# Start-up schedule of the first two token tiles: x loads, splits, low-rank steps and base products on all engines

A Trainium2 kernel in raw Bass, reviewed for correctness before it was run.

## The reference

~~~python
import numpy as np
import jax
import jax.numpy as jnp
def _softmax(x, axis=-1):
    return jax.nn.softmax(x, axis=axis)
def _gelu(x):
    return jax.nn.gelu(x, approximate=True)
def _silu(x):
    return jax.nn.silu(x)
def _sigmoid(x):
    return jax.nn.sigmoid(x)
def _layernorm(x, axis=-1, eps=1e-05):
    m = jnp.mean(x, axis=axis, keepdims=True)
    v = jnp.var(x, axis=axis, keepdims=True)
    return (x - m) / jnp.sqrt(v + eps)
def _scatter_add(tgt, idx, src, axis=0):
    return tgt.at[idx].add(src)
def _segment_sum(src, seg, n):
    return jax.ops.segment_sum(src, seg, n)
kernel_name = 'mk_adaln_ffn_d2_seqx_r8_6ceeff'
def setup_inputs(seed: int=0):
    np.random.seed(seed)
    _w = jnp.asarray
    def _rec_inputs():
        import jax
        import jax.numpy as jnp
        _rk = jax.random.key(seed)
        x = -0.000125 + 0.9999 * jax.random.normal(jax.random.fold_in(_rk, 1), (128, 32, 512), jnp.float32)
        _lenS = 32 - jax.random.randint(jax.random.fold_in(_rk, 7), (128,), 0, max(1, 32 // 4) + 1, jnp.int32)
        _lenS2 = 32 - jax.random.randint(jax.random.fold_in(_rk, 8), (128,), 0, max(1, 32 // 4) + 1, jnp.int32)
        itok_B_0_23 = jax.random.randint(jax.random.fold_in(_rk, 11), (128,), 0, 24, jnp.int32)
        itok_B_0_7 = jax.random.randint(jax.random.fold_in(_rk, 12), (128,), 0, 8, jnp.int32)
        return (x, itok_B_0_23, itok_B_0_7)
    x, itok_B_0_23, itok_B_0_7 = _rec_inputs()
    def _L0_cond_setup():
        import jax, jax.numpy as jnp
        import numpy as np
        R = 16
        ALPHA = 32
        SCALING = ALPHA / R
        SLOTS = 32
        IN_F = 512
        OUT_F = 512
        B, T = (8, 128)
        key = jax.random.key(seed)
        k1, k2, k3, k4, k5, k6 = jax.random.split(key, 6)
        x = jax.random.normal(k1, (B, T, IN_F), dtype=jnp.float32)
        adapter_mapping = jax.random.randint(k2, (B,), 0, SLOTS, dtype=jnp.int32)
        W = jax.random.normal(k3, (OUT_F, IN_F), dtype=jnp.float32) * 0.02
        b = jax.random.normal(k4, (OUT_F,), dtype=jnp.float32) * 0.02
        lora_As = jax.random.normal(k5, (SLOTS, IN_F, R), dtype=jnp.float32) * 0.02
        lora_Bs = jax.random.normal(k6, (SLOTS, R, OUT_F), dtype=jnp.float32) * 0.02
        return {'x': x, 'adapter_mapping': adapter_mapping, 'W': W, 'b': b, 'lora_As': lora_As, 'lora_Bs': lora_Bs}
    _L0_cond_all = _L0_cond_setup()
    _L0_cond_in = {k: v for k, v in _L0_cond_all.items() if k in ('W', 'b', 'lora_As', 'lora_Bs')}
    del _L0_cond_all
    def _L0_ffn_setup():
        import jax, jax.numpy as jnp
        import numpy as np
        D_MODEL = 512
        D_FF = 1376
        key = jax.random.key(seed)
        k1, k2, k3, k4 = jax.random.split(key, 4)
        x = jax.random.normal(k1, (2, 256, D_MODEL), dtype=jnp.float32)
        W_gate = jax.random.normal(k2, (D_FF, D_MODEL), dtype=jnp.float32) * D_MODEL ** (-0.5)
        W_up = jax.random.normal(k3, (D_FF, D_MODEL), dtype=jnp.float32) * D_MODEL ** (-0.5)
        W_down = jax.random.normal(k4, (D_MODEL, D_FF), dtype=jnp.float32) * D_FF ** (-0.5)
        return {'x': x, 'W_gate': W_gate, 'W_up': W_up, 'W_down': W_down}
    _L0_ffn_all = _L0_ffn_setup()
    _L0_ffn_in = {k: v for k, v in _L0_ffn_all.items() if k in ('W_gate', 'W_up', 'W_down')}
    del _L0_ffn_all
    def _L1_cond_setup():
        import jax, jax.numpy as jnp
        import numpy as np
        TOP_K = 2
        LANG_BIAS = 5.0
        SCALING = 32.0 / 16.0
        LANGUAGE_PAD_ID = -1
        key = jax.random.key(seed)
        ks = jax.random.split(key, 6)
        B, T, D, O, E, R = (4, 256, 512, 512, 8, 16)
        x = jax.random.normal(ks[0], (B, T, D), dtype=jnp.float32)
        language_ids = jax.random.randint(ks[1], (B,), 0, E).astype(jnp.int64)
        W = jax.random.normal(ks[2], (O, D), dtype=jnp.float32) * (1.0 / np.sqrt(D))
        Wr = jax.random.normal(ks[3], (E, D), dtype=jnp.float32) * (1.0 / np.sqrt(D))
        A = jax.random.normal(ks[4], (E, R, D), dtype=jnp.float32) * (1.0 / np.sqrt(D))
        Bm = jax.random.normal(ks[5], (O, R), dtype=jnp.float32) * 0.0
        Bm = jnp.broadcast_to(Bm, (E, O, R)) + jax.random.normal(ks[5], (E, O, R), dtype=jnp.float32) * 0.02
        return {'x': x, 'language_ids': language_ids, 'W': W, 'Wr': Wr, 'A': A, 'B': Bm}
    _L1_cond_all = _L1_cond_setup()
    _L1_cond_in = {k: v for k, v in _L1_cond_all.items() if k in ('W', 'Wr', 'A', 'B')}
    del _L1_cond_all
    def _L1_ffn_setup():
        import jax, jax.numpy as jnp
        import numpy as np
        R = 16
        NUM_EXPERTS = 8
        TOP_K = 2
        LORA_ALPHA = 32
        SCALING = LORA_ALPHA / R
        key = jax.random.key(seed)
        ks = jax.random.split(key, 6)
        d_in, d_out = (512, 512)
        x = jax.random.normal(ks[0], (4, 256, d_in), dtype=jnp.float32)
        W_base = jax.random.normal(ks[1], (d_out, d_in), dtype=jnp.float32) * 0.02
        b_base = jax.random.normal(ks[2], (d_out,), dtype=jnp.float32) * 0.02
        W_router = jax.random.normal(ks[3], (NUM_EXPERTS, d_in), dtype=jnp.float32) * 0.01
        A = jax.random.normal(ks[4], (NUM_EXPERTS, R, d_in), dtype=jnp.float32) * 0.02
        B = jax.random.normal(ks[5], (NUM_EXPERTS, d_out, R), dtype=jnp.float32) * 0.02
        return {'x': x, 'W_base': W_base, 'b_base': b_base, 'W_router': W_router, 'A': A, 'B': B}
    _L1_ffn_all = _L1_ffn_setup()
    _L1_ffn_in = {k: v for k, v in _L1_ffn_all.items() if k in ('W_base', 'b_base', 'W_router', 'A', 'B')}
    del _L1_ffn_all
    return {'x': x, 'itok_B_0_23': itok_B_0_23, 'itok_B_0_7': itok_B_0_7, 'L0_cond_W': _L0_cond_in['W'], 'L0_cond_b': _L0_cond_in['b'], 'L0_cond_lora_As': _L0_cond_in['lora_As'], 'L0_cond_lora_Bs': _L0_cond_in['lora_Bs'], 'L0_ffn_W_gate': _L0_ffn_in['W_gate'], 'L0_ffn_W_up': _L0_ffn_in['W_up'], 'L0_ffn_W_down': _L0_ffn_in['W_down'], 'L1_cond_W': _L1_cond_in['W'], 'L1_cond_Wr': _L1_cond_in['Wr'], 'L1_cond_A': _L1_cond_in['A'], 'L1_cond_B': _L1_cond_in['B'], 'L1_ffn_W_base': _L1_ffn_in['W_base'], 'L1_ffn_b_base': _L1_ffn_in['b_base'], 'L1_ffn_W_router': _L1_ffn_in['W_router'], 'L1_ffn_A': _L1_ffn_in['A'], 'L1_ffn_B': _L1_ffn_in['B']}
def reference(x, itok_B_0_23, itok_B_0_7, L0_cond_W, L0_cond_b, L0_cond_lora_As, L0_cond_lora_Bs, L0_ffn_W_gate, L0_ffn_W_up, L0_ffn_W_down, L1_cond_W, L1_cond_Wr, L1_cond_A, L1_cond_B, L1_ffn_W_base, L1_ffn_b_base, L1_ffn_W_router, L1_ffn_A, L1_ffn_B):
    import jax
    import jax.numpy as jnp
    def _L0_cond_ref(x, adapter_mapping, W, b, lora_As, lora_Bs):
        import jax, jax.numpy as jnp
        import numpy as np
        R = 16
        ALPHA = 32
        SCALING = ALPHA / R
        SLOTS = 32
        IN_F = 512
        OUT_F = 512
        B, T = (8, 128)
        base_out = jnp.einsum('bti,oi->bto', x, W) + b
        A = lora_As[adapter_mapping]
        Bm = lora_Bs[adapter_mapping]
        lora_h = jnp.einsum('bti,bir->btr', x, A)
        lora_out = jnp.einsum('btr,bro->bto', lora_h, Bm)
        return base_out + lora_out * SCALING
    def _L0_ffn_ref(x, W_gate, W_up, W_down):
        import jax, jax.numpy as jnp
        import numpy as np
        D_MODEL = 512
        D_FF = 1376
        out_shape = x.shape[:-1] + (W_down.shape[0],)
        xf = x.reshape(-1, x.shape[-1])
        up = jnp.einsum('td,fd->tf', xf, W_up)
        gate = jax.nn.silu(jnp.einsum('td,fd->tf', xf, W_gate))
        h = gate * up
        y = jnp.einsum('tf,df->td', h, W_down)
        return y.reshape(out_shape)
    def _L1_cond_ref(x, language_ids, W, Wr, A, B):
        import jax, jax.numpy as jnp
        import numpy as np
        TOP_K = 2
        LANG_BIAS = 5.0
        SCALING = 32.0 / 16.0
        LANGUAGE_PAD_ID = -1
        base = jnp.einsum('btd,od->bto', x, W)
        E = Wr.shape[0]
        logits = jnp.einsum('btd,ed->bte', x.astype(jnp.float32), Wr.astype(jnp.float32))
        expert_targets = language_ids
        valid = expert_targets >= 0
        tgt = jnp.where(valid, expert_targets, 0)
        bias = jax.nn.one_hot(tgt, E, dtype=logits.dtype) * LANG_BIAS
        bias = jnp.where(valid[:, None], bias, 0.0)
        logits = logits + bias[:, None, :]
        topw, topi = jax.lax.top_k(logits, TOP_K)
        weights = jax.nn.softmax(topw, axis=-1)
        gates = jnp.sum(jax.nn.one_hot(topi, E, dtype=weights.dtype) * weights[..., None], axis=-2)
        gates = gates.astype(x.dtype)
        h = jnp.einsum('btd,erd->bter', x, A)
        lora_out = jnp.einsum('bter,bte,eor->bto', h, gates, B)
        return base + SCALING * lora_out
    def _L1_ffn_ref(x, W_base, b_base, W_router, A, B):
        import jax, jax.numpy as jnp
        import numpy as np
        R = 16
        NUM_EXPERTS = 8
        TOP_K = 2
        LORA_ALPHA = 32
        SCALING = LORA_ALPHA / R
        orig_shape = x.shape
        d_in = x.shape[-1]
        x_flat = x.reshape(-1, d_in)
        logits = x_flat @ W_router.T
        probs = jax.nn.softmax(logits, axis=-1)
        topk_probs, topk_idx = jax.lax.top_k(probs, TOP_K)
        topk_probs = topk_probs / jnp.sum(topk_probs, axis=-1, keepdims=True)
        onehot = jax.nn.one_hot(topk_idx, NUM_EXPERTS, dtype=x.dtype)
        combine = jnp.einsum('nk,nke->ne', topk_probs, onehot)
        h = jnp.einsum('nd,erd->ner', x_flat, A)
        hw = h * combine[:, :, None]
        expert_out = jnp.einsum('ner,eor->no', hw, B) * SCALING
        base_out = x_flat @ W_base.T + b_base
        out = base_out + expert_out
        return out.reshape(*orig_shape[:-1], W_base.shape[0])
    x = x + _L0_ffn_ref(_L0_cond_ref(x, itok_B_0_23, L0_cond_W, L0_cond_b, L0_cond_lora_As, L0_cond_lora_Bs), L0_ffn_W_gate, L0_ffn_W_up, L0_ffn_W_down)
    x = x + _L1_ffn_ref(_L1_cond_ref(x, itok_B_0_7, L1_cond_W, L1_cond_Wr, L1_cond_A, L1_cond_B), L1_ffn_W_base, L1_ffn_b_base, L1_ffn_W_router, L1_ffn_A, L1_ffn_B)
    return x
_drawn_inputs = setup_inputs
def setup_inputs(seed=0):
    import zlib
    import numpy as np
    out = dict(_drawn_inputs(seed))
    spreads = {}
    factors = {'L0_cond_b': 7.897, 'L1_cond_Wr': 7.347, 'L1_ffn_b_base': 3.152}
    for name, (base, spread) in spreads.items():
        noise = np.random.default_rng([zlib.crc32(name.encode()), seed]).standard_normal(out[name].shape)
        drawn = base * np.exp(spread * noise) if base else spread * noise
        out[name] = jnp.asarray(drawn.astype(out[name].dtype))
    for name, factor in factors.items():
        out[name] = (out[name] * factor).astype(out[name].dtype)
    return out
~~~

## The kernel before

This version passed the check below.

Parts that the change does not touch are left out, as marked.

~~~python
import concourse.bass as bass
from concourse import mybir
F32 = mybir.dt.float32
F32R = mybir.dt.float32r
I32 = mybir.dt.int32
ALU = mybir.AluOpType
ACT = mybir.ActivationFunctionType
AXX = mybir.AxisListType.X
P = 128
TOK = 512
LANG_BIAS = 5.0
SCALING = 2.0
DMA = 16
def plain(ap):
    return ap.bitcast(F32)
def build(nc, x, slots, slot_list, langs, w0, b0, a_cols, b_rows, w_gate, w_up, w_down, wb1, rhs2, ra1, b2t, b1, out):
    NT, _, KC, _ = x.shape
    D = KC * P
    NF = w_gate.shape[0]
    NP = NF // 2
    NS = NT // 2
    n_batch = slots.shape[0] * slots.shape[1]
    SEQ = NT * TOK // n_batch
    R = 16
    GB = P // R
    GT = GB * SEQ
    NG = TOK // GT
    E = P // R
    LH = E + E * R
    TC = TOK // P
# ... lines 31 to 39 left out
    W = 4
    ROW = TOK * W
    N_W = 12
    N_OP = 8
# ... lines 44 to 156 left out
    HALF = 2 * ROW
# ... lines 158 to 221 left out
    bank_rows = nc.alloc_psum_tensor("bank", [P, 8, TOK], F32)
# ... lines 223 to 225 left out
    c_dram = nc.dram_tensor("c_scratch", [NT, KC, P, TOK], F32, kind="Internal").ap()
    t_dram = nc.dram_tensor("t_scratch", [NS, 4, 2, P, TOK], F32, kind="Internal").ap()
    x2_dram = nc.dram_tensor("x2_scratch", [NT, KC, P, TOK], F32, kind="Internal").ap()
    wgu_dram = nc.dram_tensor("wgu_scratch", [NF, 8, P, 4 * P], F32, kind="Internal").ap()
    wd_dram = nc.dram_tensor("wd_scratch", [(NP + 1) // 2, 8, P, 2, 4 * P], F32, kind="Internal").ap()
    ws_dram = nc.dram_tensor("ws_scratch", [P, 2, 4 * P], F32, kind="Internal").ap()
# ... lines 232 to 271 left out
    out11_done, out12_done, out21_done, out22_done = (sem(f"out{n}_done") for n in (11, 12, 21, 22))
    x_hi, x_lo = sem("x_hi"), sem("x_lo")
    l_hi, l_lo = sem("l_hi"), sem("l_lo")
    w0_hi_done, w0_lo_done = sem("w0_hi_done"), sem("w0_lo_done")
    ab_hi_done, a_lo_done, b_lo_done = sem("ab_hi_done"), sem("a_lo_done"), sem("b_lo_done")
    h_turned_done = sem("h_turned_done")
# ... lines 278 to 285 left out
    hg1t_done, hgt_hi_done = sem("hg1t_done"), sem("hgt_hi_done")
    def nth(t, m=KC - 1):
        return t * KC + m + 1
    KEPT = (3, 4)
    TILE_AT = list(range(2, 2 + KEPT[0])) + [0, 1] + list(range(2 + KEPT[0], NT))
# ... lines 291 to 320 left out
        return ring[ring_bank_at[ring_at[use]]]
    def ring_full(*use):
        return ring_at[use] + 1
    def ring_freed(*use):
        return freed_at[ring_at[use]]
    hgt_turn = {use[1:3]: n + 1 for n, use in enumerate([u for u in l_ring if u[0] == "th"])}
    routers = [(0, 0), (0, 1)]
    for u in range(NS):
        routers += [(1, 2 * u), (1, 2 * u + 1)]
        if u + 1 < NS:
            routers += [(0, 2 * u + 2), (0, 2 * u + 3)]
    router_turn = {r: n + 1 for n, r in enumerate(routers)}
    IDENT, MASK, LATER, EXPERT = 3, 6, 8, 9
    ZEROS, ROWS = 1, 5
    def x_parts(t):
        return [[[0], [1], [2, 3]], [[0], [1], [2], [3]]][t] if t < 2 else [[0, 1], [2, 3]]
    def x_n(t, k=KC - 1):
        return 2 * k + t + 1 if t < 2 else nth(t, k)
    def c_banks(t):
        return [ring[0], ring[1], ring[2], acc[0]] if t == 1 else acc
    def base_order(t):
        return (1, 2, 3, 0) if t > 1 else (0, 1, 2, 3)
    def close_order(t):
        return (0, 1, 2, 3) if t < 2 else (1, 2, 3, 0) if t < NT - 1 else (0, 2, 1, 3)
    def c_turn(t, m):
        return KC * t + close_order(t).index(m) + 1
    def x_ready(t, k):
        first = next(ks[0] for ks in x_parts(t) if k in ks)
        return x_in[t % 2][first], DMA * len([r for r in range(t % 2, t + 1, 2) for ks in x_parts(r) if ks[0] == first])
    W_ORDER = [1, 2, 4, 5, 6, 7, 3]
    n_groups = (NP + 1) // 2
    d_steps = [(g, i) for g in range(n_groups) for i in W_ORDER] + [("s", b) for b in range(2)]
    d_turn = {st: n for n, st in enumerate(d_steps)}
    N_D, N_EARLY = len(d_steps), len(W_ORDER) * (n_groups - 1)
# ... lines 355 to 363 left out
    ORDER = [1, 7, 6, 2, 5, 4, 3]
# ... lines 365 to 369 left out
    N_SLOT = len(slot_order)
    slot_at = {use: n for n, use in enumerate(slot_order)}
    N_G = 7 * NF
    LEAD = 10
# ... lines 374 to 377 left out
    D_ORDER = ORDER
# ... lines 379 to 382 left out
    C_ORDER = [1, 2, 3, 7, 5, 6, 4]
# ... lines 384 to 399 left out
    L_MARKS = [1, 7, 6, 5, 3, "c11", "c21", "c22", "c12"]
    def l_turn(u, mp):
        return 2 * u + mp
    def l_mark(u, mp, what):
        return nth(NT - 1) + len(L_MARKS) * l_turn(u, mp) + L_MARKS.index(what) + 1
    def gate_turn(n):
        return NF * NS + n + 1
    def x2_turn(u, n):
        return DMA * (len([t for t in range(u % 2, NT, 2) for ks in x_parts(t) if ks[0] == n]) + u // 2 + 1)
    def xs_split(u, j, h):
        return 4 * u + 2 * j + h + 1
# ... lines 411 to 414 left out
    S_SPLITS = [3, 1, 2, 4]
    PIECES = 4
    def l_place(u, i):
        (hi, hi2), (lo, lo2) = xs_hi[u % 2], xs_lo[u % 2]
        if i in (2, 3, 4):
            return t_hi[i][:, :, :], t_lo[i][:, :, :], t_raw[i][:, :, :]
        return hi2[:, 0:2, :], lo2[:, 0:2, :], xs_raw[u % 2][1][:, 0:2, :]
    HB, HR = GB // 2, P // 2
# ... lines 423 to 445 left out
    def g_views(n):
# ... lines 447 to 449 left out
        src = {1: wg_raw[r][:, 0:2, :], 2: wg_raw[r][:, 2:4, :], 4: wu_raw[r][:, 2:4, :],
               5: sums[0], 6: sums[1], 7: sums[2], 3: sums[3]}[i]
        hi, lo = (wring[n % N_W][:, half:half + 2 * P].rearrange("p (q c) -> p q c", q=2) for half in (0, 2 * P))
        return hi, lo, src[:, :, :]
    def d_views(n):
        g, i = d_steps[n]
# ... lines 456 to 465 left out
    S_OF = {5: 1, 6: 2, 7: 3, 3: 4}
    CUT = 3 * P
    def eye_at(i):
        if i == KC:
            return None, None
        return ("left", i * P) if (i + 1) * P <= CUT else ("right", i * P - CUT)
    fold_parts = [("wb1", i) for i in range(KC + 1)] + [("rhs2", k) for k in range(KC)]
    FOLD_BEHIND = dict(zip((20, 21, 25, 27, 28, 29, 30, 31, 33), fold_parts))
    def fold_views(which, i):
        if which == "wb1":
            return wb1_sb[:, i, :], m2_hi[:, i, :], m2_lo[:, i, :]
        return rhs2_sb[:, i, :], rhs2_hi[:, i, :], rhs2_lo[:, i, :]
    COP_BEHIND = dict(zip((11, 13, 14, 15, 16, 19, 20, 27, 28, 29, 30, 31, 32, 33), range(len(cop_order))))
    def sync_program(e):
        def load_x(t, ks):
            if ks[0] == 0 and t >= 2:
                e.wait_ge(x_lo, x_n(t - 2))
            part = slice(ks[0], ks[-1] + 1)
            e.dma_start(x_raw[t % 2][:, part, :], x[TILE_AT[t]][:, part, :]).then_inc(x_in[t % 2][ks[0]], DMA)
        def load_gate_up(j):
            if j >= 2:
                e.wait_ge(g_lo_done, 7 * (j - 1))
                e.wait_ge(gs_done, 4 * (j - 1))
            elif j == 0:
                e.wait_ge(x_lo, nth(NT - 2))
            e.dma_start(wg_raw[j % 2][:, :, :], w_gate[j]).then_inc(wg_in[j % 2], DMA)
            e.dma_start(wu_raw[j % 2][:, :, :], w_up[j]).then_inc(wu_in[j % 2], DMA)
        def store_gate_up(n):
            j, i = divmod(n, 7)
            e.wait_ge(g_lo_done, n + 1)
            e.dma_start(wgu_dram[j, ORDER[i]], plain(wring[n % N_W][:, :])).then_inc(w_moved[n % N_W], DMA)
        def load_c(s, q):
# ... lines 498 to 624 left out
                e.wait_ge(pe_slot, NS * N_SLOT)
            else:
                e.wait_ge(pe_acc, l_mark(u - 1, 1, {3: 7, 2: 6, 4: 3}[i]))
            e.dma_start(l_place(u, i)[2], t_dram[u, i - 1].rearrange("k p f -> p k f")).then_inc(t_in[i], DMA)
        def store_out(u, mp):
            n = l_turn(u, mp)
            for r, j, m, ready, value in (
                    (0, 0, mp, l_closed, 2 * n + 1), (2, 0, 2 + mp, gc21_done, gate_turn(n)),
                    (3, 1, 2 + mp, gc22_done, gate_turn(n)), (1, 1, mp, l_closed, 2 * n + 2)):
                e.wait_ge(ready, value)
                e.dma_start(out[2 * u + j, m], res[r][:, :]).then_inc(out_done[r], DMA)
        for ks in x_parts(0):
            load_x(0, ks)
            part = slice(ks[0], ks[-1] + 1)
            e.dma_start(w0_raw[:, part, :], w0[:, part, :]).then_inc(w0_in[ks[0]], DMA)
            if ks[0] < 2:
                load_x(1, ks)
        e.dma_start(a_table[:, :, :], a_cols).then_inc(a_table_in, DMA)
        for ks in x_parts(1)[2:]:
            load_x(1, ks)
        for t in range(NT):
            if t == 0:
                for ks in x_parts(2):
                    load_x(2, ks)
            if 1 <= t < NT - 3:
                for ks in x_parts(t + 3):
                    load_x(t + 3, ks)
            if t == NT - 3:
                for g in range(2):
                    load_gate_up(g)
            if t == 0:
                e.wait_ge(b_in, NG * DMA * 2)
                for ks in x_parts(3):
                    load_x(3, ks)
            if t == 0:
                load_down(0)
# ... lines 661 to 709 left out
    def pool_program(e):
# ... lines 711 to 838 left out
        for t in range(NT):
            for m in close_order(t):
                if t not in KEPT:
                    e.wait_ge(c_closed, c_turn(t, m))
# ... lines 843 to 882 left out
    def act_program(e):
        def split_x(t, ks=range(KC)):
            for k in ks:
                e.wait_ge(*x_ready(t, k))
                if k == 0 and t >= 2:
                    e.wait_ge(pe_acc, nth(t - 2))
                e.activation(xa_hi[t % 2][:, k, :], x_raw[t % 2][:, k, :], ACT.Copy).then_inc(x_hi, 1)
        def split_w0(k):
            e.wait_ge(w0_in[min(k, 2)], DMA)
            e.activation(w0_hi[:, k, :], w0_raw[:, k, :], ACT.Copy).then_inc(w0_hi_done, 1)
        def turn_a(t, gs=range(NG)):
            for g in gs:
                e.wait_ge(a_picked, GB * (NG * t + g + 1))
# ... lines 896 to 899 left out
        def turn_b(t):
            for g in range(NG):
                e.wait_ge(b_in, NG * DMA * (t + 1))
                if t > 1:
                    e.wait_ge(pe_acc, nth(t - 2))
                e.activation(b_hi[t % 2][:, g, :], b_raw[g][:, :], ACT.Copy).then_inc(ab_hi_done, 1)
        def lora_turn(t, gs):
            both = h_bank(t, gs)
            e.wait_ge(pe_ring, h_step(t, gs[-1]))
# ... lines 909 to 915 left out
        def lora_hi(t, gs):
            e.wait_ge(*ring_freed(*h_use(t, gs[-1])))
            if t > 1:
                e.wait_ge(pe_acc, nth(t - 2))
            e.activation(lh_hi[t % 2][:, h_tok(gs)], h_masked[:, h_tok(gs)], ACT.Copy).then_inc(lh_hi_done, 1)
        def close_c(t, m):
            e.wait_ge(pe_acc, c_turn(t, m))
            if t not in KEPT and c_stores(t) > 0:
                e.wait_ge(c_stored[m], DMA * c_stores(t))
            e.activation(c_place(t, m)[:, :], c_banks(t)[m][:, :], ACT.Identity, bias=b0_sb[:, m:m + 1]).then_inc(c_closed, 1)
        def gate_up_hi(n):
            j, i = divmod(n, 7)
            i = ORDER[i]
            hi, _, src = g_views(n)
            if i in S_OF:
                e.wait_ge(gs_done, 4 * j + {7: 1, 5: 2, 6: 3, 3: 4}[i])
            else:
                e.wait_ge((wu_in if i == 4 else wg_in)[j % 2], DMA * (j // 2 + 1))
            if n >= N_W:
                e.wait_ge(pe_slot, n - N_W + 1)
                e.wait_ge(w_moved[n % N_W], DMA * w_moves(n - N_W))
            e.activation(hi, src, ACT.Copy).then_inc(g_hi_done, 1)
        def down_hi(n):
            hi, _, src = d_views(n)
            g, i = d_steps[n]
            if g == "s":
# ... lines 942 to 946 left out
            if n >= 4:
                e.wait_ge(dt_stored[n % 4], DMA * (n // 4))
            e.activation(hi, src, ACT.Copy).then_inc(dt_hi_done, 1)
        def cop_split(s, q, i):
            n = 2 * s + q
# ... lines 952 to 957 left out
            if i in (1, 2, 3) and s == 0:
                e.wait_ge(c_closed, nth(KEPT[1]))
            elif i in (1, 2, 3):
                e.wait_ge(cst_in[{1: 0, 2: 2, 3: 3}[i]], DMA * (n - 1))
# ... lines 962 to 981 left out
        def begin_y(s, j):
            b, n = j % 2, NF * s + j
            e.wait_ge(pe_slot, slot_n(s, "g", j, 1) + 1)
            if n == 0:
                e.wait_ge(c_closed, nth(NT - 1))
            if j >= 2:
                e.wait_ge(gc21_done, n - 1)
# ... lines 989 to 1038 left out
        def fold_split(which, i):
            e.wait_ge(wb1_in if which == "wb1" else rhs2_in, DMA)
            first, hi, _ = fold_views(which, i)
            e.activation(hi, first, ACT.Copy).then_inc(fold_hi_done, 1)
        def weight_product(i):
            left, right = ring_bank("left", i, 0), ring_bank("right", i, 0)
# ... lines 1045 to 1062 left out
        def split_t(u, i):
            e.wait_ge(t_in[i], DMA * (u + 1))
            hi, _, first = l_place(u, i)
            e.activation(hi, first, ACT.Copy).then_inc(t_hi_done, 1)
        def split_s(i):
            e.wait_ge(s_sum_done, 2 * (S_SPLITS.index(i) + 1))
# ... lines 1069 to 1088 left out
        def turn_h(i, t):
            e.wait_ge(pe_ring, ring_full("th", i, t))
            bank = ring_bank("th", i, t)
            u, j = divmod(t, 2)
            if i == 0:
                if t > 0:
                    e.wait_ge(pe_ring, ring_full("rh", t - 1, 1))
                else:
                    e.wait_ge(t_stored, DMA * 4 * NS)
                e.activation(hg1t[:, :], bank[:, :], ACT.Copy).then_inc(hg1t_done, 1)
                if u > 1:
                    e.wait_ge(pe_acc, l_mark(u - 2, 1, "c12"))
            elif u > 0:
                e.wait_ge(pe_acc, l_mark(u - 1, 1, "c12"))
            hi = hg1_hi[u % 2][j] if i == 0 else hg2_hi[j]
            e.activation(hi[:, :], bank[:, :], ACT.Copy).then_inc(hgt_hi_done, 1)
        e.dma_start(slot_sb[0:1, :], slot_list).then_inc(slot_list_in, DMA)
        e.dma_start(slot_i[:, :], slots.unsqueeze(1).to_broadcast([GB, R, n_batch // GB])).then_inc(slots_in, DMA)
        for k in range(KC):
            split_x(0, (k,))
            split_w0(k)
            split_x(1, (k,))
        turn_a(0)
        lora_turn(0, (0,))
        turn_b(0)
        lora_hi(0, (0,))
        lora_turn(0, (1,))
        turn_a(1, (0,))
        lora_hi(0, (1,))
        lora_turn(1, (0,))
        turn_a(1, (1,))
        e.wait_ge(small_in, 3 * DMA)
        e.wait_ge(w0_lo_done, KC)
        close_c(0, 0)
        close_c(0, 1)
        turn_b(1)
        lora_hi(1, (0,))
        lora_turn(1, (1,))
        close_c(0, 2)
        close_c(0, 3)
        split_x(2, (0, 1))
        lora_hi(1, (1,))
        split_x(2, (2, 3))
        for t in range(1, NT):
            cops = cop_due(t)
            if t > 1:
                lora_turn(t, range(NG))
                if t < NT - 1:
                    split_x(t + 1, (0, 1))
                else:
                    for q, i in cops[:3]:
                        cop_split(0, q, i)
                    cops = cops[3:]
                lora_hi(t, range(NG))
                if t < NT - 1:
                    split_x(t + 1, (2, 3))
            if t < NT - 1:
                turn_a(t + 1)
            for q, i in cops[:2]:
                cop_split(0, q, i)
            cops = cops[2:]
            for r, m in enumerate(close_order(t)):
                close_c(t, m)
                for n in d_due(t, r):
                    down_hi(n)
# ... lines 1154 to 1247 left out
        def close_l(u, mp, what):
            n = l_turn(u, mp)
            r, bank = {"c11": (0, bank_a[0]), "c12": (1, bank_z[0])}[what]
            e.wait_ge(pe_acc, l_mark(u, mp, what))
            if n > 0:
                e.wait_ge(out_done[r], DMA * n)
            e.activation(res[r][:, :], bank[:, :], ACT.Identity, bias=b1_sb[:, mp:mp + 1]).then_inc(l_closed, 1)
        split_x2(0, 0, 0)
        weight_product(0)
# ... lines 1257 to 1322 left out
                split_t(u + 1, 1)
                if u + 2 == NS:
                    router(1, a + 2)
                turn_h(0, b + 2)
            close_l(u, 1, "c11")
            close_l(u, 1, "c12")
            if more:
                split_t(u + 1, 4)
    def dve_program(e):
        links = [0]
        def linked(op):
            links[0] += 1
            return op.then_inc(dve_chain, 1)
        def split_x(t, ks=range(KC)):
            for k in ks:
                e.wait_ge(x_hi, x_n(t, k))
                e.tensor_tensor(xa_lo[t % 2][:, k, :], x_raw[t % 2][:, k, :], plain(xa_hi[t % 2][:, k, :]),
                                ALU.subtract).then_inc(x_lo, 1)
        def split_w0(k):
            e.wait_ge(w0_hi_done, k + 1)
            e.tensor_tensor(w0_lo[:, k, :], w0_raw[:, k, :], plain(w0_hi[:, k, :]),
                            ALU.subtract).then_inc(w0_lo_done, 1)
        def turn_a(t, gs=range(NG)):
            for g in gs:
                e.wait_ge(ab_hi_done, ab_hi_n(t, "a", g))
                for b, at_col, hi_col in ((slice(0, HB), 0, HR), (slice(HB, GB), P + HR, P)):
                    a_to, a_from = a_views(t, g, b, at_col)
                    a_high, _ = a_views(t, g, b, hi_col)
                    done = e.tensor_tensor(a_to, a_from, plain(a_high), ALU.subtract)
                done.then_inc(a_lo_done, 1)
        def turn_b(t):
            for g in range(NG):
                e.wait_ge(ab_hi_done, ab_hi_n(t, "b", g))
                e.tensor_tensor(b_lo[t % 2][:, g, :], b_raw[g][:, :], plain(b_hi[t % 2][:, g, :]),
                                ALU.subtract).then_inc(b_lo_done, 1)
        def lora_in(t, gs):
            both = h_bank(t, gs)
            mine = h_masked[:, h_tok(gs)]
# ... lines 1361 to 1363 left out
            if (t, gs[0]) == (0, 0):
                e.wait_ge(pool_const, MASK)
                e.wait_ge(w0_lo_done, KC)
            if t > 0:
                e.wait_ge(lh_lo_done, h_step(t - 1, gs[-1]))
# ... lines 1369 to 1392 left out
        def gate_up_lo(n):
            e.wait_ge(g_hi_done, n + 1)
            hi, lo, src = g_views(n)
            e.tensor_tensor(lo, src, plain(hi), ALU.subtract).then_inc(g_lo_done, 1)
        def down_lo(n):
            e.wait_ge(dt_hi_done, n + 1)
            hi, lo, src = d_views(n)
            e.tensor_tensor(lo, src, plain(hi), ALU.subtract).then_inc(dt_lo_done, 1)
        def cop_begin(s, q):
            n = 2 * s + q
            in11, in12, _, in22 = c_in(s, q)
            if s == 0:
                e.wait_ge(c_closed, nth(KEPT[1]))
            else:
                for r in (0, 1, 3):
# ... lines 1408 to 1513 left out
        def split_t(u, i):
            e.wait_ge(t_hi_done, t_split(u, i))
            hi, lo, first = l_place(u, i)
            e.tensor_tensor(lo, first, plain(hi), ALU.subtract).then_inc(t_lo_done, 1)
        def split_s(i):
            e.wait_ge(fold_hi_done, len(fold_parts) + S_SPLITS.index(i) + 1)
# ... lines 1520 to 1531 left out
        def fold_rest(which, i):
            e.wait_ge(fold_hi_done, fold_parts.index((which, i)) + 1)
            first, hi, lo = fold_views(which, i)
            e.tensor_tensor(lo, first, plain(hi), ALU.subtract).then_inc(fold_lo_done, 1)
        def weight_product(i):
            if i < KC:
# ... lines 1538 to 1618 left out
        def turn_h(i, t):
            e.wait_ge(hgt_hi_done, hgt_turn[i, t])
            u, j = divmod(t, 2)
            hi, lo = (hg1_hi[u % 2][j], hg1_lo[u % 2][j]) if i == 0 else (hg2_hi[j], hg2_lo[j])
            e.tensor_tensor(lo[:, :], ring_bank("th", i, t)[:, :], plain(hi[:, :]),
                            ALU.subtract).then_inc(dve_freed, 1)
        def route_h(t):
            for half in range(2):
                e.wait_ge(pe_ring, ring_full("rh", t, half))
                part = lx[t % 4][:, 2 * half:2 * half + 2, LH:2 * LH]
                e.tensor_tensor(part, part, ring_bank("rh", t, half)[:, 0:2 * LH].rearrange("p (c n) -> p c n", c=2),
                                ALU.add).then_inc(dve_freed, 1)
        linked(e.memset(plain(warm[:, :]), 0.0))
        assert links[0] == ZEROS
        linked(e.memset(h_turned[:, :, :, :], 0.0))
        e.wait_ge(pool_const, 1)
        linked(e.tensor_single_scalar(r_i[:, :], part_i[:, :], R - 1, ALU.bitwise_and))
        e.wait_ge(dve_chain, links[0])
        linked(e.tensor_copy(r_f[:, :], r_i[:, :]))
        e.wait_ge(dve_chain, links[0])
        for k in range(KC):
            split_x(0, (k,))
            split_w0(k)
            split_x(1, (k,))
            if k == 0:
                e.wait_ge(slots_in, DMA)
                linked(e.tensor_scalar(row_i[:, :], slot_i[:, :], float(R), r_f[:, 0:1], ALU.mult, ALU.add))
                assert links[0] == ROWS
        turn_a(0)
        lora_in(0, (0,))
        turn_b(0)
        lora_rest(0, (0,))
        lora_in(0, (1,))
        turn_a(1, (0,))
        lora_rest(0, (1,))
        lora_in(1, (0,))
        turn_a(1, (1,))
        turn_b(1)
        lora_rest(1, (0,))
        lora_in(1, (1,))
        split_x(2, (0,))
        lora_rest(1, (1,))
        split_x(2, (1, 2, 3))
        for t in range(1, NT):
            cops = cop_due(t)
            if t > 1:
                for i in {2: (3,), 3: (1, 2, 3, 4)}.get(t, ()):
                    down_sum(t - 2, i)
                lora_in(t, range(NG))
                if t < NT - 1:
                    split_x(t + 1, (0,))
                else:
                    for n in gate_due(t)[:2]:
                        gate_up_lo(n)
                lora_rest(t, range(NG))
                if t < NT - 1:
                    split_x(t + 1, (1, 2, 3))
            if t < NT - 1:
                turn_a(t + 1)
            if t == 2:
                down_sum(0, 4)
# ... lines 1680 to 1711 left out
        linked(e.tensor_tensor(lang_hot[:, :, :], lang_f[:, :].unsqueeze(2).to_broadcast([P, n_lang_cols, E]),
                               expert_f[:, :].unsqueeze(1).to_broadcast([P, n_lang_cols, E]), ALU.is_equal))
        def make(s, j, ks):
            for k in ks:
                if s == 0 and LEAD + 7 * j + k < N_G:
                    gate_up_lo(LEAD + 7 * j + k)
# ... lines 1718 to 1826 left out
    def pe_program(e):
        def mm(out_ap, lhs, rhs, start, stop):
            return e.matmul(out_ap, lhs, rhs, start=start, stop=stop, skip_group_check=True)
        def mm3(out_ap, w_hi, w_lo, v_hi, v_lo, start, stop):
            mm(out_ap, w_hi, v_hi, start, False)
            mm(out_ap, w_hi, v_lo, False, False)
            return mm(out_ap, w_lo, v_hi, False, stop)
        def take_ring(*use):
            n = ring_at[use]
# ... lines 1836 to 1849 left out
                e.wait_ge(*ring_freed("h", 1, 1))
            elif t == 3:
                e.wait_ge(c_closed, c_turn(1, 1))
            else:
                e.wait_ge(*ring_freed("h", t - 2, 0))
            return banks[KC + ring_bank_at[ring_at["h", t, 0]] + g]
        def lora_in(t, gs):
            for g in gs:
                bank = take_h(t, g)
                e.wait_ge(a_lo_done, a_n(t, g))
                for w in range(2):
                    at_tok = g * GT + w * GT // 2
                    first = P if w == 0 else 0
                    for k in range(KC):
                        if g == 0 and w == 0:
                            e.wait_ge(x_lo, x_n(t, k))
                        done = mm(by_turn(bank[:, w * GT:(w + 1) * GT]), a_both[:, g, k, first:first + P],
                                  xa[t % 2][:, :, k, at_tok:at_tok + GT // 2], k == 0, k == KC - 1)
            done.then_inc(pe_ring, 1)
        def cond_base(t, m, k):
            mm3(c_banks(t)[m][:, :], w0_hi[:, k, m * P:(m + 1) * P], w0_lo[:, k, m * P:(m + 1) * P],
                xa_hi[t % 2][:, k, :], xa_lo[t % 2][:, k, :], k == 0, False)
        def cond_lora(t, m, g):
            s = t % 2
            tok = slice(g * GT, (g + 1) * GT)
            done = mm3(c_banks(t)[m][:, tok], b_hi[s][:, g, m * P:(m + 1) * P], b_lo[s][:, g, m * P:(m + 1) * P],
                       lh_hi[s][:, tok], lh_lo[s][:, tok], False, g == NG - 1)
            if g == NG - 1:
                done.then_inc(pe_acc, 1)
        def take_slot(n):
            if n < N_G:
# ... lines 1881 to 1884 left out
        BANK_OF = {1: bank_a, 2: bank_a, 7: bank_w, 6: bank_y, 4: bank_y, 5: bank_z, 3: bank_z}
        def gate_up(s, j, i):
            b, n = j % 2, NF * s + j
            bank = BANK_OF[i][b]
            if s == 0 and j == 0 and i in (1, 7):
                e.wait_ge(c_closed, c_turn(NT - 1, 0 if i == 1 else 2))
# ... lines 1891 to 1909 left out
            if s == 0 and j == 1 and i == 1:
                for marked in (bank_y[1], bank_z[1]):
                    mm(marked[:, :], wt[:, 0:P], cop_hi[i][:, 0, :], True, True)
            for q in range(2):
                done = mm3(bank[:, :], wt[:, q * P:(q + 1) * P], wt[:, (2 + q) * P:(3 + q) * P],
                           cop_hi[i][:, q, :], cop_lo[i][:, q, :], q == 0 and i in (1, 7), q == 1)
            done.then_inc(pe_slot, 1)
        def down(s, i, p):
            n = op_n(s, i, p)
            bank = BANK_OF[i]
            wt = take_slot(slot_n(s, "d", i, p))
            e.wait_ge(op_lo_done, n + 1)
            for mp in (1, 0):
                if p == 0:
# ... lines 1924 to 1929 left out
                    if i == 5:
                        e.wait_ge(dyz_done, 2 * s + 2)
                done = mm3(bank[mp][:, :], wt[:, mp * P:(mp + 1) * P], wt[:, (2 + mp) * P:(3 + mp) * P],
                           op_hi[n % N_OP][:, :], op_lo[n % N_OP][:, :], p == 0 and i in (1, 7), p == NP - 1)
            done.then_inc(pe_slot, 1)
        def down_single(s, half):
# ... lines 1936 to 1941 left out
            for mp in range(2):
                w_hi, w_lo = wt[:, mp * P:(mp + 1) * P], wt[:, (2 + mp) * P:(3 + mp) * P]
                first, second = (bank_a, bank_z) if half == 0 else (bank_y, bank_w)
                mm3(first[mp][:, :], w_hi, w_lo, h10_hi[0][:, :], h10_lo[0][:, :], False, True)
                done = mm3(second[mp][:, :], w_hi, w_lo, h10_hi[1][:, :], h10_lo[1][:, :], False, True)
            done.then_inc(pe_slot, 1)
        def weight_product(i):
# ... lines 1949 to 1957 left out
        def route_x(t):
# ... lines 1959 to 1964 left out
            for c in range(TC):
                bank = take_ring("rx", t, c)
                tok = slice(c * P, (c + 1) * P)
                for k in range(KC):
                    done = mm3(bank[:, 0:2 * LH], x_hi_[:, k, tok], x_lo_[:, k, tok],
                               xt_hi[:, k, :], xt_lo[:, k, :], k == 0, k == KC - 1)
                done.then_inc(pe_ring, 1)
        def turn_h(i, t):
            bank = take_ring("th", i, t)
            if t == 0:
                e.wait_ge(pool_const, IDENT)
            e.wait_ge(hg_done[i], t + 1)
            flat = hg[i][t % 2][:, :, :, :].rearrange("p c e r -> p c (e r)")
            for c in range(TC):
                done = e.transpose(bank[:, c * P:(c + 1) * P], flat[:, c, :], ident[:, :])
            done.then_inc(pe_ring, 1)
        def route_h(t):
# ... lines 1982 to 1984 left out
            for half in range(2):
                bank = take_ring("rh", t, half)
                for c2 in range(2):
                    c = 2 * half + c2
                    done = mm(bank[:, c2 * LH:(c2 + 1) * LH], hg1t[:, c * P:(c + 1) * P], ra2[:, :], True, True)
                done.then_inc(pe_ring, 1)
        def out_product(u, mp, i):
            n = l_turn(u, mp)
            bank = BANK_OF[i][0]
            hi, lo = m2_hi, m2_lo
            rows, cols = {1: 0, 2: 2, 4: 2}.get(i, 0), slice(mp * P, (mp + 1) * P)
            if i == 1:
# ... lines 1997 to 2021 left out
            if i in S_OF:
                e.wait_ge(fold_lo_done, len(fold_parts) + S_SPLITS.index(S_OF[i]) + 1)
                hi, lo = s_hi[S_OF[i]], s_lo[S_OF[i]]
            if i == 4:
                cols = slice((2 + mp) * P, (3 + mp) * P)
            for k in range(2):
                done = mm3(bank[:, :], hi[:, rows + k, cols], lo[:, rows + k, cols],
                           v_hi[:, k, :], v_lo[:, k, :], k == 0 and i in (1, 7), k == 1)
            if i in L_MARKS:
                done.then_inc(pe_acc, 1)
        CLOSING = {"c11": (bank_a, 0, 0), "c21": (bank_y, 0, 2), "c22": (bank_w, 1, 2), "c12": (bank_z, 1, 0)}
        def out_h1(u, mp, what):
            bank, j, half = CLOSING[what]
            if what == "c22":
                e.wait_ge(p7s_done, gate_turn(l_turn(u, mp)))
            e.wait_ge(*ring_freed("th", 0, 2 * u + j))
            cols = slice((half + mp) * P, (half + mp + 1) * P)
            mm3(bank[0][:, :], m2_hi[:, KC, cols], m2_lo[:, KC, cols],
                hg1_hi[u % 2][j][:, :], hg1_lo[u % 2][j][:, :], False, False)
        def out_h2(u, mp, what):
            bank, j, half = CLOSING[what]
            if (u, mp) == (0, 0):
                e.wait_ge(pool_late, 2)
            e.wait_ge(*ring_freed("th", 1, 2 * u + j))
            cols = slice((half + mp) * P, (half + mp + 1) * P)
            mm3(bank[0][:, :], b2_hi[:, cols], b2_lo[:, cols], hg2_hi[j][:, :], hg2_lo[j][:, :],
                False, True).then_inc(pe_acc, 1)
        e.wait_ge(dve_chain, ZEROS)
        for _ in range(9):
            mm(ring[3][:, :], warm[:, 0:P], warm[:, :], True, True)
        for k in range(KC):
            for t, ms in ((0, range(KC)), (1, range(KC - 1))):
                if k == 3:
                    lora_in(0, (t,))
                bank, hi, lo = c_banks(t), xa_hi[t], xa_lo[t]
                e.wait_ge(x_hi, x_n(t, k))
                if t == 0:
                    e.wait_ge(w0_hi_done, k + 1)
                for m in ms:
                    mm(bank[m][:, :], w0_hi[:, k, m * P:(m + 1) * P], hi[:, k, :], k == 0, False)
                e.wait_ge(x_lo, x_n(t, k))
                for m in ms:
                    mm(bank[m][:, :], w0_hi[:, k, m * P:(m + 1) * P], lo[:, k, :], False, False)
                if t == 0:
                    e.wait_ge(w0_lo_done, k + 1)
                for m in ms:
                    mm(bank[m][:, :], w0_lo[:, k, m * P:(m + 1) * P], hi[:, k, :], False, False)
        def lora_out_half(t, g):
            e.wait_ge(lh_lo_done, h_step(t, g))
            e.wait_ge(b_lo_done, NG * (t + 1))
            for m in close_order(t):
                cond_lora(t, m, g)
        lora_out_half(0, 0)
        lora_in(1, (0,))
        lora_out_half(0, 1)
        e.wait_ge(c_closed, c_turn(0, 0))
        cond_base(1, KC - 1, 0)
        lora_in(1, (1,))
        cond_base(1, KC - 1, 1)
        cond_base(1, KC - 1, 2)
        cond_base(1, KC - 1, 3)
        lora_out_half(1, 0)
        lora_out_half(1, 1)
        for t in range(2, NT):
            for r, m in enumerate(base_order(t)):
                if t == 2 and m == 0:
                    e.wait_ge(c_closed, c_turn(1, KC - 1))
                elif t == 2:
                    e.wait_ge(c_closed, c_turn(0, m))
                else:
                    e.wait_ge(c_closed, c_turn(t - 1, m))
                for k in range(KC):
                    if r == 0:
                        e.wait_ge(x_lo, x_n(t, k))
                    cond_base(t, m, k)
                if r == 1:
                    lora_in(t, range(NG))
            e.wait_ge(lh_lo_done, h_step(t))
            e.wait_ge(b_lo_done, NG * (t + 1))
            for m in close_order(t):
                for g in range(NG):
                    cond_lora(t, m, g)
        for s in range(NS):
            for kind, n, i in slot_order:
                if kind == "g":
                    gate_up(s, n, i)
                elif kind == "d":
                    down(s, n, i)
                else:
# ... lines 2111 to 2167 left out
def kernel(x, itok_B_0_23, itok_B_0_7, L0_cond_W, L0_cond_b, L0_cond_lora_As, L0_cond_lora_Bs,
# ... lines 2169 to 2184 left out
    B, S, D = x.shape
# ... lines 2186 to 2208 left out
    arrays = {k: np.ascontiguousarray(v) for k, v in arrays.items()}
    nc = bacc.Bacc("TRN2", target_bir_lowering=False, num_devices=1)
    args = {k: nc.dram_tensor(f"in_{k}", v.shape, mybir.dt.from_np(v.dtype), kind="ExternalInput").ap()
            for k, v in arrays.items()}
    out = nc.dram_tensor("out", (n_tiles, D // P, P, TOK), F32, kind="ExternalOutput").ap()
# ... lines 2214 to 2218 left out
~~~

## The change

The start-up no longer interleaves tiles 0 and 1 chunk by chunk. Tile 0's x and w0 chunks are loaded, split and multiplied first, and tile 1's chunks fill the gaps left by tile 0's low-rank chain. Tile 1's x now arrives in two transfers instead of four, and the special count `x_n` gives way to the uniform `nth`. Tile 0's four closes run together, before tile 1's low-rank turn.

~~~diff
--- before.py
+++ after.py
@@ -332,11 +332,9 @@
     router_turn = {r: n + 1 for n, r in enumerate(routers)}
     IDENT, MASK, LATER, EXPERT = 3, 6, 8, 9
     ZEROS, ROWS = 1, 5
     def x_parts(t):
-        return [[[0], [1], [2, 3]], [[0], [1], [2], [3]]][t] if t < 2 else [[0, 1], [2, 3]]
-    def x_n(t, k=KC - 1):
-        return 2 * k + t + 1 if t < 2 else nth(t, k)
+        return [[0], [1], [2, 3]] if t == 0 else [[0, 1], [2, 3]]
     def c_banks(t):
         return [ring[0], ring[1], ring[2], acc[0]] if t == 1 else acc
     def base_order(t):
         return (1, 2, 3, 0) if t > 1 else (0, 1, 2, 3)
@@ -478,9 +476,9 @@
     COP_BEHIND = dict(zip((11, 13, 14, 15, 16, 19, 20, 27, 28, 29, 30, 31, 32, 33), range(len(cop_order))))
     def sync_program(e):
         def load_x(t, ks):
             if ks[0] == 0 and t >= 2:
-                e.wait_ge(x_lo, x_n(t - 2))
+                e.wait_ge(x_lo, nth(t - 2))
             part = slice(ks[0], ks[-1] + 1)
             e.dma_start(x_raw[t % 2][:, part, :], x[TILE_AT[t]][:, part, :]).then_inc(x_in[t % 2][ks[0]], DMA)
         def load_gate_up(j):
             if j >= 2:
@@ -636,12 +634,10 @@
         for ks in x_parts(0):
             load_x(0, ks)
             part = slice(ks[0], ks[-1] + 1)
             e.dma_start(w0_raw[:, part, :], w0[:, part, :]).then_inc(w0_in[ks[0]], DMA)
-            if ks[0] < 2:
-                load_x(1, ks)
         e.dma_start(a_table[:, :, :], a_cols).then_inc(a_table_in, DMA)
-        for ks in x_parts(1)[2:]:
+        for ks in x_parts(1):
             load_x(1, ks)
         for t in range(NT):
             if t == 0:
                 for ks in x_parts(2):
@@ -1106,27 +1102,29 @@
         e.dma_start(slot_i[:, :], slots.unsqueeze(1).to_broadcast([GB, R, n_batch // GB])).then_inc(slots_in, DMA)
         for k in range(KC):
             split_x(0, (k,))
             split_w0(k)
-            split_x(1, (k,))
-        turn_a(0)
+        split_x(1, (0,))
+        turn_a(0, (0,))
+        split_x(1, (1,))
+        turn_a(0, (1,))
         lora_turn(0, (0,))
+        split_x(1, (2,))
         turn_b(0)
         lora_hi(0, (0,))
+        split_x(1, (3,))
         lora_turn(0, (1,))
         turn_a(1, (0,))
         lora_hi(0, (1,))
-        lora_turn(1, (0,))
         turn_a(1, (1,))
         e.wait_ge(small_in, 3 * DMA)
         e.wait_ge(w0_lo_done, KC)
-        close_c(0, 0)
-        close_c(0, 1)
+        for m in close_order(0):
+            close_c(0, m)
+        lora_turn(1, (0,))
         turn_b(1)
         lora_hi(1, (0,))
         lora_turn(1, (1,))
-        close_c(0, 2)
-        close_c(0, 3)
         split_x(2, (0, 1))
         lora_hi(1, (1,))
         split_x(2, (2, 3))
         for t in range(1, NT):
@@ -1334,9 +1332,9 @@
             links[0] += 1
             return op.then_inc(dve_chain, 1)
         def split_x(t, ks=range(KC)):
             for k in ks:
-                e.wait_ge(x_hi, x_n(t, k))
+                e.wait_ge(x_hi, nth(t, k))
                 e.tensor_tensor(xa_lo[t % 2][:, k, :], x_raw[t % 2][:, k, :], plain(xa_hi[t % 2][:, k, :]),
                                 ALU.subtract).then_inc(x_lo, 1)
         def split_w0(k):
             e.wait_ge(w0_hi_done, k + 1)
@@ -1638,22 +1636,26 @@
         e.wait_ge(dve_chain, links[0])
         for k in range(KC):
             split_x(0, (k,))
             split_w0(k)
-            split_x(1, (k,))
             if k == 0:
                 e.wait_ge(slots_in, DMA)
                 linked(e.tensor_scalar(row_i[:, :], slot_i[:, :], float(R), r_f[:, 0:1], ALU.mult, ALU.add))
                 assert links[0] == ROWS
-        turn_a(0)
+        split_x(1, (0,))
+        turn_a(0, (0,))
+        split_x(1, (1,))
+        turn_a(0, (1,))
         lora_in(0, (0,))
+        split_x(1, (2,))
         turn_b(0)
         lora_rest(0, (0,))
+        split_x(1, (3,))
         lora_in(0, (1,))
         turn_a(1, (0,))
         lora_rest(0, (1,))
+        turn_a(1, (1,))
         lora_in(1, (0,))
-        turn_a(1, (1,))
         turn_b(1)
         lora_rest(1, (0,))
         lora_in(1, (1,))
         split_x(2, (0,))
@@ -1861,9 +1863,9 @@
                     at_tok = g * GT + w * GT // 2
                     first = P if w == 0 else 0
                     for k in range(KC):
                         if g == 0 and w == 0:
-                            e.wait_ge(x_lo, x_n(t, k))
+                            e.wait_ge(x_lo, nth(t, k))
                         done = mm(by_turn(bank[:, w * GT:(w + 1) * GT]), a_both[:, g, k, first:first + P],
                                   xa[t % 2][:, :, k, at_tok:at_tok + GT // 2], k == 0, k == KC - 1)
             done.then_inc(pe_ring, 1)
         def cond_base(t, m, k):
@@ -2048,39 +2050,42 @@
                 False, True).then_inc(pe_acc, 1)
         e.wait_ge(dve_chain, ZEROS)
         for _ in range(9):
             mm(ring[3][:, :], warm[:, 0:P], warm[:, :], True, True)
-        for k in range(KC):
-            for t, ms in ((0, range(KC)), (1, range(KC - 1))):
-                if k == 3:
-                    lora_in(0, (t,))
-                bank, hi, lo = c_banks(t), xa_hi[t], xa_lo[t]
-                e.wait_ge(x_hi, x_n(t, k))
-                if t == 0:
-                    e.wait_ge(w0_hi_done, k + 1)
-                for m in ms:
-                    mm(bank[m][:, :], w0_hi[:, k, m * P:(m + 1) * P], hi[:, k, :], k == 0, False)
-                e.wait_ge(x_lo, x_n(t, k))
-                for m in ms:
-                    mm(bank[m][:, :], w0_hi[:, k, m * P:(m + 1) * P], lo[:, k, :], False, False)
-                if t == 0:
-                    e.wait_ge(w0_lo_done, k + 1)
-                for m in ms:
-                    mm(bank[m][:, :], w0_lo[:, k, m * P:(m + 1) * P], hi[:, k, :], False, False)
+        def base_chunk(t, k, ms):
+            bank, hi, lo = c_banks(t), xa_hi[t], xa_lo[t]
+            e.wait_ge(x_hi, nth(t, k))
+            if t == 0:
+                e.wait_ge(w0_hi_done, k + 1)
+            for m in ms:
+                mm(bank[m][:, :], w0_hi[:, k, m * P:(m + 1) * P], hi[:, k, :], k == 0, False)
+            e.wait_ge(x_lo, nth(t, k))
+            for m in ms:
+                mm(bank[m][:, :], w0_hi[:, k, m * P:(m + 1) * P], lo[:, k, :], False, False)
+            if t == 0:
+                e.wait_ge(w0_lo_done, k + 1)
+            for m in ms:
+                mm(bank[m][:, :], w0_lo[:, k, m * P:(m + 1) * P], hi[:, k, :], False, False)
         def lora_out_half(t, g):
             e.wait_ge(lh_lo_done, h_step(t, g))
             e.wait_ge(b_lo_done, NG * (t + 1))
             for m in close_order(t):
                 cond_lora(t, m, g)
+        for k in range(KC):
+            base_chunk(0, k, range(KC))
+        lora_in(0, (0,))
+        base_chunk(1, 0, range(KC - 1))
+        lora_in(0, (1,))
+        base_chunk(1, 1, range(KC - 1))
+        base_chunk(1, 2, range(KC - 1))
         lora_out_half(0, 0)
+        lora_out_half(0, 1)
         lora_in(1, (0,))
-        lora_out_half(0, 1)
+        base_chunk(1, 3, range(KC - 1))
+        lora_in(1, (1,))
         e.wait_ge(c_closed, c_turn(0, 0))
-        cond_base(1, KC - 1, 0)
-        lora_in(1, (1,))
-        cond_base(1, KC - 1, 1)
-        cond_base(1, KC - 1, 2)
-        cond_base(1, KC - 1, 3)
+        for k in range(KC):
+            cond_base(1, KC - 1, k)
         lora_out_half(1, 0)
         lora_out_half(1, 1)
         for t in range(2, NT):
             for r, m in enumerate(base_order(t)):
@@ -2091,9 +2096,9 @@
                 else:
                     e.wait_ge(c_closed, c_turn(t - 1, m))
                 for k in range(KC):
                     if r == 0:
-                        e.wait_ge(x_lo, x_n(t, k))
+                        e.wait_ge(x_lo, nth(t, k))
                     cond_base(t, m, k)
                 if r == 1:
                     lora_in(t, range(NG))
             e.wait_ge(lh_lo_done, h_step(t))
~~~

## The check

The check is the build for the chip, then a run in the instruction-level simulator with its race detector on. The run must end, and the outputs must be finite and agree with the reference within bounds. The ways it can end:

A. it passes
B. a data race: two accesses to the same memory (SBUF, PSUM or DRAM) that nothing orders, a PSUM bank conflict among them
C. a semaphore race: a wait that different increments can meet, or an increment or clear that is not ordered with a wait and can change what the wait sees
D. deadlock or hang: instructions wait on each other for ever, whether the build finds the cycle, the simulator stops, or the run times out
E. NaN or inf turns up in an output or on the way
F. wrong values: finite, but they differ from the reference by more than the check allows
G. a read of memory that was never written or still holds another tile's data, or an access out of bounds
H. the build refuses the kernel: no space, an operand or instruction that the hardware rules do not allow, or a check of the builder such as low-precision accumulation
I. the chip stops the program with an error

## The review, before the run

Sizes from the shapes: NT = 8, KC = 4, NG = 2, and `nth(t, k)` = 4t + k + 1.

**x_hi and x_lo counts.** Only ACT increments `x_hi` and only DVE increments `x_lo`. ACT now splits (0,0..3) and then (1,0), (1,1), (1,2), (1,3), with other work between. The counts are therefore 1..4 and 5..8, which is what `nth` gives. DVE follows the same order. Every visible `x_n` use is replaced. A use in an unshown part would be a NameError.

**x loads.** Tile 1 uses `x_in[1][0]` and `x_in[1][2]`, 16 each. `x_ready(1, 1)` finds first = 0 and count 1; `x_ready(3, 0)` finds 2. `x2_turn` derives its counts from `x_parts`, so it follows. `load_x(2)` waits for `x_lo` 4, which now means all of tile 0; `load_x(3)` waits for 8. Each semaphore has one transfer in flight.

**xa reuse.** ACT's `split_x(2)` waits for `pe_acc` 4. PE reads xa[0] in `base_chunk(0, ...)` and both `lora_in(0, ...)`, all before `lora_out_half(0, 1)`. xa[1] is likewise covered by `pe_acc` 8.

**a_both reuse.** It has no tile index, so `turn_a(1, g)` overwrites what `lora_in(0, g)` reads. ACT still runs `lora_turn(0, (1,))`, which waits on `pe_ring` for (0,1), before both `turn_a(1, ...)` calls. DVE's part follows `ab_hi_done`. The order of `ab_hi_done` (a00, a01, b0, a10, a11, b1) and of `a_lo_done` is unchanged.

**The h bank.** Tile 1 holds ring[0..2], so the early h steps appear to share ring[3]. PE still takes (0,0), (0,1), (1,0), (1,1) in that order, and DVE frees them in that order.

**Deadlock walk, the riskiest part.**
- PE `lora_in(0, 0)` needs `a_lo_done` 1. DVE gets there after `split_x(1, 0)`, and ACT does both pieces before `lora_turn(0, (0,))`.
- PE `lora_in(0, 1)` sits behind `base_chunk(1, 0)`, which needs `x_lo` 5, already made. It also needs the bank freed by DVE `lora_in(0, 0)`.
- PE `base_chunk(1, 2)` needs `x_lo` 7. DVE splits (1,2) after `lora_in(0, 0)`, and ACT splits it after `lora_turn(0, (0,))`. Neither needs a later PE step.
- ACT's closes of tile 0 need `pe_acc` 1..4, hence `lora_rest(0, 1)`. DVE does that before `lora_in(1, 0)`, which is the DVE step that needs ACT's `lora_turn(1, (0,))` after the closes. The moved `turn_a(1, (1,))` on DVE also precedes `lora_in(1, 0)`, and on ACT it precedes the closes.
- PE `lora_in(1, 0)` needs `x_lo` 8 and `a_lo_done` 3, both made by then. PE `lora_in(1, 1)` needs (1,0) freed and `a_lo_done` 4; the first follows from closes that PE has already fed, and the second needs no close.
- PE then waits for `c_closed` 1, which ACT gave before `lora_turn(1, (0,))`.
- `turn_b(1)` now follows all four closes. The closes do not need it, and gathering b for tile 1 needs only tile 0's b released.
- `small_in` is now awaited before `lora_turn(1, (0,))`. A producer depending on that turn would hang. No shown line makes that link.

**PSUM.** Tile 1's m = 3 takes acc[0] only after `e.wait_ge(c_closed, c_turn(0, 0))`. The Trainium skill's PSUM page says a first matmul clears written-bits over its whole bank. Each accumulator starts once at k == 0 and owns its bank until closed. ACT reads a closed bank while PE writes other banks.

**h_masked, h_turned, lh.** `lora_in(1, (0,))` waits for `lh_lo_done` of (0,0). ACT's `lora_hi(0, (1,))` still precedes `lora_turn(1, (0,))`.

**Indices and numerics.** `cond_base(1, KC - 1, k)` has m = 3 and runs k = 0..3, as before. `base_chunk(1, k, range(KC - 1))` covers m = 0..2 for all four k. No product is lost or doubled, and the accumulation order within each bank is the same.

**Least trusted place.** The unshown pool program and buffer aliasing. Tile 1's splits now end after the first of tile 0's low-rank writes, so an implicit reliance on the old order would surface there. The explicit `w0_lo_done` waits remain.

Chances: A 88%, B 4%, C 1%, D 4%, E 0.5%, F 1%, G 0.5%, H 1%, I 0%.

Forecast: A.

## The result

The version passed the check. It also gave the right result on a Trainium2 chip.

## Which parts matter

Each of these was run through the same check:

- the change without its part at lines 336 to 482 (from `return [[[0], [1], [2, 3]], [[0], [1], [2], [3]]][t] if t < 2 else [[0`) of the kernel before: passed the check

## Why

The version passed, so the orders below held. They are worked out from the code; every slip named here is not run.

**The counts of `x_hi` and `x_lo`.** ACT and DVE both now split tile 0's four chunks first and tile 1's four after them, so both counts run 1 to 4 and then 5 to 8. That is what `nth(t, k)` = 4t + k + 1 gives. DVE's wait and PE's waits had to move with the new order; the sync program's `load_x` did not, as the partial run below shows.
- Had DVE's `split_x` kept `x_n`, its wait for chunk 3 of tile 0 would have asked for `x_hi` 7. ACT makes the seventh only in `split_x(1, (2,))`, after `lora_turn(0, (0,))`. That turn waits for PE's `lora_in(0, (0,))`, which stands after `base_chunk(0, 3)`, and `base_chunk(0, 3)` needs the very split DVE has not made. That would be a deadlock.
- Had `base_chunk(1, 2, ...)` kept `x_n`, it would have asked for 6, already met by the split of chunk 1. No printed wait ahead of it on PE reaches ACT's `split_x(1, (2,))`, so PE could have read chunk 2 of `xa_hi[1]` before its write. Chunks 0 and 1 would still have been covered, because DVE splits each before the `turn_a(0, ...)` whose `a_lo_done` PE awaits in the `lora_in(0, ...)` ahead of that chunk.

**PE against ACT in the low-rank steps.** ACT's order is `split_x(1, (1,))`, `turn_a(0, (1,))`, `lora_turn(0, (0,))`, `split_x(1, (2,))`. PE's order is `lora_in(0, (0,))`, `base_chunk(1, 0, ...)`, `lora_in(0, (1,))`, and only then chunks 1 and 2. Chunk 0 of tile 1 needs count 5, which ACT gives before it waits for PE. Chunk 2 needs count 7, which ACT gives after `lora_turn(0, (0,))`. Had `base_chunk(1, 2, ...)` been put ahead of `lora_in(0, (0,))`, PE would wait at the earlier line for a split that ACT makes only after PE's later line.

**Closes of tile 0.** Each waits on `e.wait_ge(pe_acc, c_turn(t, m))`, and PE gives 1 to 4 in `lora_out_half(0, 1)`. That stands ahead of `e.wait_ge(c_closed, c_turn(0, 0))` in PE's program. Had this wait been placed before `lora_out_half(0, 1)`, PE would have waited for a close fed by its own later line. ACT now closes before `lora_turn(1, (0,))`. PE reaches `lora_out_half(0, 1)` without needing that turn, so the order has no cycle.

**Bank `acc[0]`.** Tile 1's m = 3 uses the bank that tile 0's m = 0 used. The `c_closed` wait lets ACT finish reading before PE's first matmul there. `cond_base(1, KC - 1, k)` still has m = 3 and runs all four k, and `base_chunk` covers m = 0 to 2, so no product is lost or doubled.

**Reuse of `x_raw` and the x semaphores.** `load_x(2)` waits for `x_lo` 4, which DVE gives only after its last read of `x_raw[0]`, itself after ACT's read. For tile 1, `x_ready(1, 1)` gives 16 on `x_in[1][0]`, matching the joined transfer; `x_ready(3, 0)` gives 32.

**What the partial run decides.** With lines 336 to 482 left as they were, tile 1 arrives in four pieces and `load_x(2)` waits for `x_n(0)` = 7, stricter than 4; `load_x(3)` waits for 8 either way. It passed too. So neither the joined transfer nor the looser wait is needed for a right result, and the rest of the change does not rest on them.

**Not settled.** No run separates the new orders on PE, ACT and DVE from one another. The pool program's side of `a_picked` and `b_in`, and the producer of `small_in`, are in lines left out; the pass shows that they do not hang, not why.

## On a chip

The version did run on a Trainium2 chip and gave the right result, so the usual open question is closed for that run. A simulator pass alone leaves open real timing: the Trainium skill's PSUM page says that two engines meeting in one bank and quadrant raise an error and spoil data, and here the `c_closed` and `pe_acc` waits in the code are what keep PE and ACT apart on a closed bank.

## The review in hindsight

The forecast of A was right. The deciding step was the deadlock walk, above all the two lines on tile 1's chunks: `base_chunk(1, 0)` "needs `x_lo` 5, already made", and for chunk 2 "Neither needs a later PE step". Together with the counts "1..4 and 5..8, which is what `nth` gives", they cover main places in the printed code where the new order could have locked up or let a wait pass early.

The review also placed `lora_out_half(0, 1)` ahead of the `c_closed` wait by noting closes "that PE has already fed", and it rightly flagged the earlier `small_in` wait as unproven.

One small weakness: "gathering b for tile 1 needs only tile 0's b released" is stated as a fact, though no printed line shows what that gather waits for. The result does not contradict it.

## What to carry to other kernels

When a start-up is reordered across engines that share a running count, list the increments in the new order and recompute every wait on that count; a leftover formula from the old interleaving can lock up in one place and pass too early in another. Then, for each wait on an in-order engine, check that its producer does not stand behind a wait for a later line of the same engine. Here the run without the joined transfer and the looser reuse wait also passed, so the rest of this change does not depend on them; a loosened reuse wait still has to be checked against the last read of the buffer it guards.
